# A change to a kernel

A Trainium2 kernel in Tile for eight cores. Each change is traced through the code before it is run; then its result is given, and at the end why.

## The inputs

From the reference program:

~~~python
kernel_name = 'mk_macaron_d1_jaxref_r8_a7a9cc'
~~~

The reference program's inputs, by name, type and shape, before any split over the cores:

~~~text
L0_attn_x: bfloat16 [8, 512, 128]
L0_attn_w_qkv: bfloat16 [192, 128]
L0_attn_w_proj: bfloat16 [128, 128]
L0_attn_q_gain: bfloat16 [16]
L0_ffn_router_w: bfloat16 [8, 128]
L0_ffn_rg: bfloat16 [8, 128, 512]
L0_ffn_ru: bfloat16 [8, 128, 512]
L0_ffn_rd: bfloat16 [8, 512, 128]
L0_ffn_sg: bfloat16 [128, 1024]
L0_ffn_su: bfloat16 [128, 1024]
L0_ffn_sd: bfloat16 [1024, 128]
~~~

## The kernel

This version passes the check below. Parts that the changes do not touch are left out, as marked.

~~~python
import numpy as np
import ml_dtypes
import concourse.bass as bass
from concourse import mybir
AF = mybir.ActivationFunctionType
ALU = mybir.AluOpType
AX = mybir.AxisListType
BF = mybir.dt.bfloat16
F16 = mybir.dt.float16
F32 = mybir.dt.float32
I32 = mybir.dt.int32
EPS = float(np.finfo(np.float32).eps)
GRP = [list(range(8))]
W = 64
CAP = 640.0
OFF = 1000.0
ASC = 1.0 / 64
GMAX = 21.0
def input_shard_spec():
    return {"L0_attn_x": (("core_a", "core_b", "hbm"), None, None)}
def bc(ap, axis, n):
    u = ap.unsqueeze(axis)
    shape = list(u.shape)
    shape[axis] = n
    return u.to_broadcast(shape)
def kernel(tc, ins, outs):
    nc = tc.nc
    V, A, G, T, S = nc.vector, nc.scalar, nc.gpsimd, nc.tensor, nc.sync
# ... lines 29 to 32 left out
    c16 = np.concatenate([np.eye(128), ut, np.ones((128, 128)), np.tile(np.arange(W)[None] - OFF, (128, 1)), ut - 1.0,
                          np.tile(np.arange(128)[None], (128, 1)), tok, np.tile(128.0 * np.arange(6)[None], (128, 1)),
                          np.tile((np.arange(16) > 0)[None], (128, 1))], 1).astype(np.float16)
# ... lines 36 to 39 left out
    tie = np.tile((-1e-30 * np.arange(8))[None], (128, 1))
# ... lines 41 to 43 left out
    c32 = np.concatenate([np.eye(128), cs, tie, selh, np.tile(640.0 * np.arange(8)[None], (128, 1))], 1).astype(np.float32)
# ... lines 45 to 48 left out
    with tc.sbuf_pool(name="w", bufs=1) as wp, tc.sbuf_pool(name="a", bufs=1) as ap, tc.sbuf_pool(name="s", bufs=2) as sp:
      if True:
        x0 = wp.tile([128, 4, 128], BF, name="x0")
        vpid = V.partition_id()
        dum = wp.tile([128, 1], F32, name="dum")
# ... lines 54 to 57 left out
        k16 = wp.tile([128, NC16], F16, name="k16")
        A.dma_start(out=k16[:, 0:384], in_=c16_d[:, 0:384])
        A.dma_start(out=k16[:, 384:NC16], in_=c16_d[:, 384:NC16])
        rw = wp.tile([8, 128], BF, name="rw")
        S.dma_start(out=rw[:], in_=ins["L0_ffn_router_w"][:, :])
        k32 = wp.tile([128, 212], F32, name="k32")
        A.dma_start(out=k32[:], in_=c32_d[:, :])
        tw = wp.tile([64, 5, 128], BF, name="tw")
        S.dma_start(out=tw[:, 0:3, :], in_=ins["L0_attn_w_qkv"].rearrange("(k p) h -> p k h", p=64))
        S.dma_start(out=tw[:, 3:5, :], in_=ins["L0_attn_w_proj"].rearrange("(k p) h -> p k h", p=64))
        sg = wp.tile([128, 1024], BF, name="sg")
        su = wp.tile([128, 1024], BF, name="su")
        sd = wp.tile([128, 8, 128], BF, name="sd")
# ... lines 71 to 73 left out
        gain_b = wp.tile([128, 16], BF, name="gain_b")
        S.dma_start(out=gain_b[:], in_=ins["L0_attn_q_gain"][:].unsqueeze(0).to_broadcast([128, 16]))
        pid = S.partition_id()
        rmask = wp.tile([128, 16], F32, name="rmask")
        S.dma_start(out=rmask[:], in_=tri_d[bass.ds(pid, 1), :].to_broadcast([128, 16]))
        eg = wp.tile([128, 1, 512], BF, name="eg")
        eu = wp.tile([128, 1, 512], BF, name="eu")
        ed = wp.tile([128, 4, 128], BF, name="ed")
# ... lines 82 to 84 left out
        rg = wp.tile([128, 8, 512], BF, name="rg")
        ru = wp.tile([128, 8, 512], BF, name="ru")
        rd = wp.tile([128, 8, 4, 128], BF, name="rd")
        def load_experts():
            for e in range(8):
                S.dma_start(out=rg[:, e], in_=ins["L0_ffn_rg"][e])
                S.dma_start(out=ru[:, e], in_=ins["L0_ffn_ru"][e])
                S.dma_start(out=rd[:, e], in_=ins["L0_ffn_rd"][e].rearrange("(p c) h -> p c h", c=4))
# ... lines 93 to 97 left out
        thr, rst = k16[:, o + 320:o + 326], k16[:, o + 326:o + 342]
        id16, u16, one16, iot = k16[:, 0:128], k16[:, 128:256], k16[:, 256:384], k16[:, 384:384 + W]
        QX = [ap.tile([128, 4, 128], F16, name="Q%d" % i) for i in range(2)]
        KS = [ap.tile([128, 4, 128], F16, name="K%d" % i) for i in range(2)]
# ... lines 102 to 105 left out
        va = ap.tile([128, 4, 4, 9], F16, name="va")
        G.memset(va[:], 1.0)
        rwT = wp.tile([128, 8], F32, name="rwT")
        rwb = wp.tile([128, 8], BF, name="rwb")
        rsum = wp.tile([128, 8], F32, name="rsum")
        idb = wp.tile([128, 128], BF, name="idb")
        V.tensor_copy(idb[:], id16)
        oneb = wp.tile([128, 128], BF, name="oneb")
        V.tensor_copy(oneb[:], one16)
        with tc.psum_pool(name="pp0", bufs=1) as pp0:
            pr = pp0.tile([128, 8], BF, name="pr", tag="m")
# ... lines 117 to 119 left out
            ps = pp0.tile([128, 8], F32, name="ps", tag="m2")
            T.matmul(ps[:], lhsT=oneb[:], rhs=rwb[:], start=True, stop=True)
            V.tensor_copy(rsum[:], ps[:])
        def rsqrt(v, n, iters, nm):
            *_, y = rsqrt_steps(v, n, iters, nm)
            return y
        def rsqrt_steps(v, n, iters, nm):
            y = sp.tile([128, n], F32, name="ry" + nm, tag="ry%d" % n)
            t = sp.tile([128, n], F32, name="rt" + nm, tag="rt%d" % n)
            u = sp.tile([128, n], F32, name="ru" + nm, tag="ru%d" % n)
# ... lines 130 to 142 left out
        def stats(x, nm, iters=3):
            st = sp.tile([128, 4, 6], F32, name="st" + nm, tag="st")
            mv = sp.tile([128, 4, 2], F32, name="mv" + nm, tag="mv")
            for j in range(4):
                V.bn_stats(st[:, j, :], x[:, j, :])
                V.bn_aggr(mv[:, j, :], st[:, j, :])
            vv = sp.tile([128, 8], F32, name="vv" + nm, tag="vv")
            V.tensor_scalar(vv[:, 0:4], mv[:, :, 1], 1e-5, None, ALU.add)
            V.tensor_scalar(vv[:, 4:8], mv[:, :, 1], 1.0 + EPS, EPS * 1e-5, ALU.mult, ALU.add)
            return mv, rsqrt(vv[:], 8, iters, nm)
        def centre(x, mv, nm):
            xc = sp.tile([128, 4, 128], F32, name="xc" + nm, tag="xc")
            for j in range(4):
                V.tensor_scalar(xc[:, j, :], x[:, j, :], mv[:, j, 0:1], None, ALU.subtract)
            return xc
        def ffn(x, y, nm, hi, mid=None):
            with tc.psum_pool(name="pg" + nm, bufs=2) as pg, tc.psum_pool(name="pu" + nm, bufs=2) as pu, \
                    tc.psum_pool(name="pacc" + nm, bufs=1) as pacc, tc.psum_pool(name="pm" + nm, bufs=3) as pm:
                ffn_body(x, y, nm, hi, pg, pu, pacc, pm, mid)
        def ffn_body(x, y, nm, hi, pg, pu, pacc, pm, mid):
            AD = BF if hi else F16
            asc = 1.0 if hi else ASC
            nt = 2 if hi else 1
            def small(n, shape, dt=F32):
                return sp.tile(shape, dt, name=n + nm, tag=n, bufs=1)
            mv, rs = stats(x, nm)
            xc = centre(x, mv, nm)
            xcT = sp.tile([128, 512], F32, name="xcT" + nm, tag="xcT", bufs=1)
            pt = pm.tile([128, 512], F32, name="pt" + nm, tag="m")
# ... lines 172 to 174 left out
            pl = pm.tile([128, 4, 8], F32, name="pl" + nm, tag="m")
            for j in range(4):
                T.matmul(pl[:, j, :], lhsT=xcT[:, 128 * j:128 * j + 128], rhs=rwT[:], start=True, stop=True)
            L = small("L", [128, 4, 8])
            V.tensor_tensor(L[:], pl[:], bc(tieb, 1, 4), ALU.add)
            hs = [sp.tile([128, 4, 128], F16, name="h%d" % k + nm, tag="h%d" % k, bufs=1) for k in range(nt)]
            if hi:
                h32 = sp.tile([128, 4, 128], F32, name="h32" + nm, tag="h32", bufs=1)
# ... lines 183 to 188 left out
            for k in range(nt):
                ph = pm.tile([128, 512], F16, name="ph%d" % k + nm, tag="m")
                for j in range(4):
                    T.transpose(ph[:, 128 * j:128 * j + 128], hs[k][:, j, :], id16)
                hTk = sp.tile([128, 512], F16, name="hT%d" % k + nm, tag="hT%d" % k, bufs=1)
                A.copy(hTk[:], ph[:])
# ... lines 195 to 202 left out
            V.tensor_reduce(m2[:], L2[:], axis=AX.X, op=ALU.max)
            mk = small("mk", [128, 4, 8], F16)
            V.tensor_tensor(mk[:], L[:], bc(m2[:], 2, 8), ALU.is_ge)
            pk = pm.tile([128, 96], F32, name="pk" + nm, tag="m")
            T.matmul(pk[:, 0:32], lhsT=one16, rhs=mk[:].rearrange("p j e -> p (j e)"), start=True, stop=True)
            T.matmul(pk[:, 32:64], lhsT=u16, rhs=mk[:].rearrange("p j e -> p (j e)"), start=True, stop=True)
            full = pk[:, 64:96].rearrange("p (a b e) -> p a b e", a=2, b=2)
            mk4 = mk[:].rearrange("p (a b) e -> p a b e", b=2)
            for b in range(2):
                T.matmul(full, lhsT=u16, rhs=bc(mk4[:, :, b, :], 2, 2), start=(b == 0), stop=False, skip_group_check=True)
            T.matmul(full[:, :, 1, :], lhsT=id16, rhs=mk4[:, :, 0, :], start=False, stop=False, skip_group_check=True)
            for b in range(2):
                T.matmul(full[:, 1, :, :], lhsT=one16, rhs=bc(mk4[:, 0, b, :], 1, 2), start=False, stop=(b == 1), skip_group_check=True)
            cnt = small("cnt", [128, 8])
            V.tensor_reduce(cnt[:], pk[:, 0:32].rearrange("p (j e) -> p e j", e=8), axis=AX.X, op=ALU.add)
            call = sp.tile([128, 8, 8], F32, name="call" + nm, tag="call" + nm, bufs=1)
# ... lines 219 to 222 left out
            rk = small("rk", [128, 4, 8], F16)
            V.scalar_tensor_tensor(rk[:].rearrange("p j e -> p (j e)"), mk[:].rearrange("p j e -> p (j e)"), -OFF, pk[:, 32:64], ALU.mult, ALU.add)
            flag = small("flag", [128, 1])
            V.tensor_reduce(flag[:], pk[:, 0:32], axis=AX.X, op=ALU.max)
# ... lines 227 to 230 left out
            acc = pacc.tile([128, 4, 128], F32, name="acc" + nm, tag="acc")
            uid = [0]
            def hidden(act, gT, N, wg, wu, cw):
                uid[0] += 1
                pgt = pg.tile([128, 512], F32, name="g%d" % uid[0] + nm, tag="g")
                put = pu.tile([128, 512], F32, name="u%d" % uid[0] + nm, tag="u")
# ... lines 237 to 240 left out
                sl = sp.tile([128, 512], F32 if hi else F16, name="sl%d" % uid[0] + nm, tag="sl")
                A.activation(sl[:], pgt[:], AF.Silu)
                if hi:
                    a32 = sp.tile([128, 512], F32, name="a32%d" % uid[0] + nm, tag="a32", bufs=3)
                    V.tensor_tensor(a32[:], put[:], sl[:], ALU.mult)
                    A.copy(act[0], a32[:])
                    (G if uid[0] % 2 else V).tensor_tensor(act[1], a32[:], act[0], ALU.subtract)
                else:
                    V.scalar_tensor_tensor(act[0], put[:], asc, sl[:], ALU.mult, ALU.mult)
            sgv, suv = (w[:].rearrange("p (m c) -> p c m", c=8) for w in (sg, su))
            acts = [sp.tile([128, 8, 512], AD, name="acts%d" % k + nm, tag="acts%d" % k, bufs=1) for k in range(nt)]
# ... lines 252 to 260 left out
            wd = small("wd", [128, 4, 8])
            V.tensor_tensor(wd[:], mk[:], bc(w2[:], 2, 8), ALU.mult)
            eqt = small("eqt", [128, 4, 8])
            V.tensor_tensor(eqt[:], eq[:], bc(th[:], 2, 8), ALU.mult)
# ... lines 265 to 274 left out
            for c in range(8):
                for j in range(4):
                    for k in range(nt):
                        T.matmul(acc[:, j, :], lhsT=acts[k][:, c, 128 * j:128 * j + 128], rhs=sd[:, c, :], start=(c == 0 and j == 0 and k == 0), stop=False, skip_group_check=True)
            def routed(ps, acc, first):
                n2 = nm + "p%d" % ps
                it = iot
                if ps:
                    it_t = sp.tile([128, W], F16, name="it" + n2, tag="it")
                    V.tensor_scalar(it_t[:], iot, float(W * ps), None, ALU.add)
                    it = it_t[:]
                hg = [sp.tile([128, 8, 4, W], F16, name="hg%d" % k + n2, tag="hg%d" % k, bufs=1) for k in range(nt)]
                ST = sp.tile([128, 4, 4, 128], F16, name="ST" + n2, tag="ST", bufs=1)
                ohs = []
                for j in range(4):
                    oh = sp.tile([128, 8, W], F16, name="oh" + n2, tag="oh%d" % j, bufs=1)
# ... lines 291 to 293 left out
                    for k in range(nt):
                        pd = pm.tile([128, 8, W], F32, name="pd" + n2, tag="m")
                        T.matmul(pd[:].rearrange("p e c -> p (e c)"), lhsT=hs[k][:, j, :], rhs=ohf, start=True, stop=True)
                        A.copy(hg[k][:, :, j, :], pd[:])
                for j in range(4):
                    pw = pm.tile([128, 4, 128], F16, name="pw" + n2, tag="m")
                    for q in range(4):
                        T.transpose(pw[:, q, :], ohs[j][:, 128 * q:128 * q + 128], id16)
                    A.copy(ST[:, j], pw[:])
                pws = pm.tile([128, 4, 4, 4], F32, name="pws" + n2, tag="m")
# ... lines 304 to 310 left out
                for q in range(4):
                    acs = []
                    for e in (2 * q, 2 * q + 1):
                        ac = [sp.tile([128, 4, 4 * W], AD, name="ac%d" % k + n2, tag="ac%d" % k, bufs=3) for k in range(nt)]
# ... lines 315 to 320 left out
                    pe = pm.tile([128, 4, 128], F32, name="pe" + n2, tag="m")
                    for j in range(4):
                        for c in range(4):
                            for k in range(nt):
                                for eo in range(2):
                                    T.matmul(pe[64 * eo:64 * eo + 64, j, :], lhsT=acs[eo][k][:, c, W * j:W * j + W], rhs=rd[:, 2 * q + eo, c, :], start=(j == 0 and c == 0 and k == 0), stop=(c == 3 and k == nt - 1), skip_group_check=True)
                    ev = [sp.tile([128, 4, 128], AD, name="eo%d" % k + n2, tag="eo%d" % k) for k in range(nt)]
                    if hi:
                        e32 = sp.tile([128, 4, 128], F32, name="e32" + n2, tag="e32")
# ... lines 330 to 334 left out
                    for j in range(4):
                        for k in range(nt):
                            T.matmul(acc[:, j, :], lhsT=ST[:, j, q, :], rhs=ev[k][:, j, :], start=(first and q == 0 and j == 0 and k == 0), stop=(q == 3 and k == nt - 1), skip_group_check=True)
            if mid:
                mid(pm)
            routed(0, acc, False)
            V.scalar_tensor_tensor(y[:], acc[:], 0.5 / asc, x[:], ALU.mult, ALU.add)
            fl = nc.values_load(flagi[0:1, 0:1], min_val=0, max_val=128)
            with tc.If(fl > W):
                acc2 = pacc.tile([128, 4, 128], F32, name="acc2" + nm, tag="acc")
                routed(1, acc2, True)
                V.scalar_tensor_tensor(y[:], acc2[:], 0.5 / asc, y[:], ALU.mult, ALU.add)
        i128r = wp.tile([128, 128, 8], F16, name="i128r")
        msk = wp.tile([128, 2, 128], BF, name="msk")
        w3 = tw[:].rearrange("p k (g c) -> p (k g) c", c=64)
        tab = ap.tile([64, 10, 64], F32, name="t_ab")
        tsc = ap.tile([64, 10], BF, name="t_sc")
        thp = ap.tile([64, 10], F32, name="t_thp")
        thn = ap.tile([64, 10], F32, name="t_thn")
        q1 = ap.tile([64, 10, 64], BF, name="t_q1")
        q2 = ap.tile([64, 10, 64], BF, name="t_q2")
        def tern_a():
            A.activation(tab[:], w3, AF.Abs)
        def tern_b():
            sm = ap.tile([64, 10], F32, name="t_sm")
            V.tensor_reduce(sm[:], tab[:], axis=AX.X, op=ALU.add)
            V.tensor_scalar(tsc[:], sm[:], 1.0 / 64, None, ALU.mult)
            V.tensor_scalar(tsc[:], tsc[:], float(np.float32(ml_dtypes.bfloat16(1e-8))), None, ALU.max)
            V.tensor_scalar(thp[:], tsc[:], 0.501953125, None, ALU.mult)
            V.tensor_scalar(thn[:], tsc[:], -0.501953125, None, ALU.mult)
        def tern_c():
            V.tensor_tensor(q1[:], w3, bc(thp[:], 2, 64), ALU.is_gt)
            V.tensor_tensor(q2[:], w3, bc(thn[:], 2, 64), ALU.is_lt)
        def tern_d():
            G.tensor_tensor(q1[:], q1[:], q2[:], ALU.subtract)
            G.tensor_tensor(q1[:], q1[:], bc(tsc[:], 2, 64), ALU.mult)
            G.tensor_tensor(q1[:], q1[:], w3, ALU.subtract)
            G.tensor_tensor(q1[:], q1[:], w3, ALU.add)
        def tern_e(pm):
            pt = pm.tile([128, 320], BF, name="t_pt", tag="m")
            q1v = q1[:].rearrange("p (k g) c -> p k (g c)", g=2)
            for k in range(5):
                T.transpose(pt[:, 64 * k:64 * k + 64], q1v[:, k, :], idb[0:64, 0:64])
            wT = wp.tile([128, 320], BF, name="wT")
            A.copy(wT[:], pt[:])
            return wT
        hd = nc.dram_tensor("hd", [8, 128, 1024], F16)
        ed_d = nc.dram_tensor("ed_d", [8, 5, 128, 128], F32)
        def gather(out, table, idx):
            G.indirect_dma_start(out=out, out_offset=None, in_=table, in_offset=bass.IndirectOffsetOnAxis(ap=idx, axis=0))
        def ffn_ep(x, y):
            with tc.psum_pool(name="epg", bufs=2) as pg, tc.psum_pool(name="epu", bufs=2) as pu, \
                    tc.psum_pool(name="epacc", bufs=1) as pacc, tc.psum_pool(name="epm", bufs=3) as pm:
                ET = mybir.EngineType
                with tc.manual_schedule(engines={ET.PE, ET.Activation, ET.DVE, ET.Pool}):
                    ffn_ep_body(x, y, pg, pu, pacc, pm)
        def ffn_ep_body(x, y, pg, pu, pacc, pm):
            nm = "E"
            def small(n, shape, dt=F32):
                return sp.tile(shape, dt, name=n + nm, tag=n + nm, bufs=1)
            xT = sp.tile([128, 512], BF, name="xT" + nm, tag="xT", bufs=1)
            pt = pm.tile([128, 512], BF, name="pt" + nm, tag="m")
            for j in range(4):
                T.transpose(pt[:, 128 * j:128 * j + 128], x[:, j, :], idb[:])
            A.copy(xT[:], pt[:])
            tern_a()
            pl = pm.tile([128, 4, 8], F32, name="pl" + nm, tag="m")
            for j in range(4):
                T.matmul(pl[:, j, :], lhsT=xT[:, 128 * j:128 * j + 128], rhs=rwb[:], start=True, stop=True)
            st = small("st", [128, 4, 6])
            mv = small("mv", [128, 4, 2])
            for j in range(4):
                V.bn_stats(st[:, j, :], x[:, j, :])
            for j in range(4):
                V.bn_aggr(mv[:, j, :], st[:, j, :])
            vv = small("vv", [128, 8])
            V.tensor_scalar(vv[:, 0:4], mv[:, :, 1], 1e-5, None, ALU.add)
            V.tensor_scalar(vv[:, 4:8], mv[:, :, 1], 1.0 + EPS, EPS * 1e-5, ALU.mult, ALU.add)
            ms = small("ms", [128, 4, 8])
            V.tensor_tensor(ms[:], bc(mv[:, :, 0], 2, 8), bc(rsum[:], 1, 4), ALU.mult)
            steps = rsqrt_steps(vv[:], 8, 3, nm)
            next(steps)
            V.tensor_tensor(ms[:], bc(tieb, 1, 4), ms[:], ALU.subtract)
            next(steps)
            L = small("L", [128, 4, 8])
            V.tensor_tensor(L[:], pl[:], ms[:], ALU.add)
            next(steps)
            m1 = small("m1", [128, 4])
            V.tensor_reduce(m1[:], L[:], axis=AX.X, op=ALU.max)
            next(steps)
            eq = small("eq", [128, 4, 8])
            V.tensor_tensor(eq[:], L[:], bc(m1[:], 2, 8), ALU.is_equal)
            next(steps)
            L2 = small("L2", [128, 4, 8])
            V.scalar_tensor_tensor(L2[:], eq[:], -1e30, L[:], ALU.mult, ALU.add)
            next(steps)
            m2 = small("m2", [128, 4])
            V.tensor_reduce(m2[:], L2[:], axis=AX.X, op=ALU.max)
            next(steps)
            mk = small("mk", [128, 4, 8], F16)
            V.tensor_tensor(mk[:], L[:], bc(m2[:], 2, 8), ALU.is_ge)
            *_, rs = steps
            mall = small("mall", [128, 8, 32], F16)
            hx = small("hx", [128, 4, 2, 128], F16)
            with tc.collective(replica_groups=GRP, shared_outs=[mall[:], hd[:, :, :]], sems=2) as cc:
                rm, rh = cc.sems
                inc = cc.remote_dma_broadcast_einops(mall[:], mk[:].rearrange("p j e -> p (j e)"), remote_sem=rm, repeat="R p f -> S p R f")
                h32 = small("h32", [128, 4, 128])
                for j in range(4):
                    V.tensor_scalar(h32[:, j, :], x[:, j, :], mv[:, j, 0:1], rs[:, j:j + 1], ALU.subtract, ALU.mult)
                A.copy(hx[:, :, 0, :], h32[:])
                V.tensor_tensor(hx[:, :, 1, :], h32[:], hx[:, :, 0, :], ALU.subtract)
                inc2 = cc.remote_dma_broadcast_einops(hd[:, :, :], hx[:].rearrange("p j k c -> p (j k c)"), remote_sem=rh, repeat="R p f -> S R p f")
                V.tensor_copy(i128r[:], bc(i128, 2, 8))
                cc.wait_inc(rm, inc, acquire=[mall[:]])
                cc.wait_inc(rh, inc2, acquire=[hd[:, :, :]])
            hT = []
            for k in range(2):
                ph = pm.tile([128, 512], F16, name="ph%d" % k + nm, tag="m")
                for j in range(4):
                    T.transpose(ph[:, 128 * j:128 * j + 128], hx[:, j, k, :], id16)
                hTk = sp.tile([128, 512], F16, name="hT%d" % k + nm, tag="hT%d" % k, bufs=1)
                A.copy(hTk[:], ph[:])
                hT.append(hTk)
            def gate_up(i, gT, N, wg, wu, cw):
                pgt = pg.tile([128, 512], F32, name="g" + i + nm, tag="g")
                put = pu.tile([128, 512], F32, name="u" + i + nm, tag="u")
                for dst, w in ((pgt, wg), (put, wu)):
                    for c in range(cw):
                        for k in range(2):
                            T.matmul(dst[:, N * c:N * c + N], lhsT=w(c), rhs=gT[k], start=(k == 0), stop=(k == 1))
                return pgt, put
            def product(i, gu, act, eng):
                sl = sp.tile([128, 512], F32, name="sl" + i + nm, tag="sl")
                A.activation(sl[:], gu[0][:], AF.Silu)
                a32 = sp.tile([128, 512], F32, name="a32" + i + nm, tag="a32", bufs=3)
                V.tensor_tensor(a32[:], gu[1][:], sl[:], ALU.mult)
                def split():
                    A.copy(act[0], a32[:])
                    eng.tensor_tensor(act[1], a32[:], act[0], ALU.subtract)
                return split
            sgv, suv = (w[:].rearrange("p (m c) -> p c m", c=8) for w in (sg, su))
            acts = [sp.tile([128, 8, 512], BF, name="acts%d" % k + nm, tag="acts%d" % k, bufs=1) for k in range(2)]
            def shared_gu(c):
                return gate_up("s%d" % c, [h[:] for h in hT], 512, lambda _: sgv[:, c, :], lambda _: suv[:, c, :], 1)
            def shared_prod(c, gu, eng):
                return product("s%d" % c, gu, [acts[k][:, c, :] for k in range(2)], eng)
            me = small("me", [128, 16, 2], F16)
            V.tensor_copy(me[:].rearrange("p t b -> p (t b)").unsqueeze(2), mall[:].rearrange("p r (j e) -> p (r j) e", e=8)[:, :, bass.ds(vpid, 1)])
            M2 = small("M2", [128, 16], F16)
            V.tensor_tensor(M2[:], me[:, :, 0], me[:, :, 1], ALU.add)
            Ci = small("Ci", [128, 16], F16)
            V.tensor_tensor_scan(Ci[:], one16[:, 0:16], M2[:], 0.0, ALU.mult, ALU.add)
            mt = small("mt", [128, 32, 2], F16)
            V.tensor_tensor(mt[:], tokc, bc(me[:].rearrange("p t b -> p (t b)"), 2, 2), ALU.mult)
            pr = pm.tile([128, 16, 2], F32, name="pr" + nm, tag="m")
            T.matmul(pr[:], lhsT=um1, rhs=bc(M2[:], 2, 2), start=True, stop=False, skip_group_check=True)
            T.matmul(pr[:, :, 1], lhsT=id16, rhs=me[:, :, 0], start=False, stop=False, skip_group_check=True)
            T.matmul(pr[:], lhsT=one16, rhs=bc(Ci[:], 2, 2), start=False, stop=True, skip_group_check=True)
            gu = shared_gu(0)
            gu1 = shared_gu(1)
            rk = small("rk", [128, 32], F16)
            V.tensor_copy(rk[:], pr[:].rearrange("p t b -> p (t b)"))
            ge = small("ge", [128, 32, 6], F16)
            V.tensor_tensor(ge[:], bc(rk[:], 2, 6), bc(thr, 1, 32), ALU.is_ge)
            hs_ = small("hs_", [128, 32], F16)
            with nc.allow_low_precision("small integers"):
                V.tensor_reduce(hs_[:], ge[:, :, 1:6], axis=AX.X, op=ALU.add)
            lo = small("lo", [128, 32], F16)
            V.scalar_tensor_tensor(lo[:], hs_[:], -128.0, rk[:], ALU.mult, ALU.add)
            shared_prod(0, gu, G)()
            Bs = [sp.tile([128, 128, 8], F16, name="B%d" % q + nm, tag="B%d" % q, bufs=1) for q in range(4)]
            def onehot(q):
                V.tensor_tensor(Bs[q][:], i128r[:], bc(lo[:, 8 * q:8 * q + 8], 1, 128), ALU.is_equal)
            onehot(0)
            gd = small("gd", [128, 32, 5], F16)
            V.tensor_tensor(gd[:], ge[:, :, 0:5], ge[:, :, 1:6], ALU.subtract)
            AV = small("AV", [128, 32, 2, 5], F16)
            V.tensor_tensor(AV[:], bc(gd[:], 2, 2), bc(mt[:], 3, 5), ALU.mult)
            pi = pm.tile([128, 2, 5], F32, name="pi" + nm, tag="m")
            for q in range(4):
                if q:
                    onehot(q)
                for t in range(8):
                    T.matmul(pi[:].rearrange("p c h -> p (c h)"), lhsT=Bs[q][:, :, t], rhs=AV[:, 8 * q + t].rearrange("p c h -> p (c h)"), start=(q == 0 and t == 0), stop=(q == 3 and t == 7), skip_group_check=True)
            acc = pacc.tile([128, 4, 128], F32, name="acc" + nm, tag="acc")
            def warm(n):
                for _ in range(n):
                    T.matmul(acc[:].rearrange("p j h -> p (j h)"), lhsT=id16, rhs=hT[0][:], start=True, stop=True, skip_group_check=True)
            gu2 = shared_gu(2)
            warm(5)
            idx = small("idx", [128, 5], I32)
            pis = small("pis", [128, 2, 5])
            V.tensor_copy(pis[:], pi[:])
            V.scalar_tensor_tensor(idx[:], pis[:, 1, :], 512.0, pis[:, 0, :], ALU.mult, ALU.add)
            V.tensor_copy(rg[:, 0, 0:2], idx[:, 0:2])
            load_experts()
            gx = [sp.tile([128, 256], F16, name="gx%d" % t, tag="gx%d" % t, bufs=1) for t in range(5)]
            for t in range(5):
                gather(gx[t][:], hd.rearrange("r p (j c) -> (r p j) c", c=256), idx[:, t:t + 1])
            split1 = shared_prod(1, gu1, V)
            split2 = shared_prod(2, gu2, V)
            split1()
            split2()
            tern_b()
            for i in range(2):
                V.tensor_tensor(msk[:, i, :], u16, id16, ALU.add)
            mr = small("mr", [128, 8, 32], F16)
            V.tensor_tensor(mr[:], mall[:], bc(rmask[:, 0:8], 2, 32), ALU.mult)
            mb = small("mb", [128, 8], F16)
            with nc.allow_low_precision("small integers"):
                V.tensor_reduce(mb[:], mr[:].rearrange("p r (j e) -> p e (r j)", e=8), axis=AX.X, op=ALU.add)
            pf = pm.tile([128, 4, 8], F32, name="pf" + nm, tag="m")
            full = pf[:].rearrange("p (a b) e -> p a b e", a=2)
            mk4 = mk[:].rearrange("p (a b) e -> p a b e", b=2)
            for b in range(2):
                T.matmul(full, lhsT=u16, rhs=bc(mk4[:, :, b, :], 2, 2), start=(b == 0), stop=False, skip_group_check=True)
            T.matmul(full[:, :, 1, :], lhsT=id16, rhs=mk4[:, :, 0, :], start=False, stop=False, skip_group_check=True)
            for b in range(2):
                T.matmul(full[:, 1, :, :], lhsT=one16, rhs=bc(mk4[:, 0, b, :], 1, 2), start=False, stop=False, skip_group_check=True)
            T.matmul(pf[:], lhsT=one16, rhs=bc(mb[:], 1, 4), start=False, stop=True, skip_group_check=True)
            egv, euv = (w[:, 0].rearrange("p (m c) -> p c m", c=4) for w in (eg, eu))
            eo = small("eo", [128, 5, 128])
            gTs, gus, acs, splits = {}, {}, {}, {}
            def stage_t(t):
                ph = pm.tile([128, 2, 128], F16, name="phg%d" % t + nm, tag="m")
                for k in range(2):
                    T.transpose(ph[:, k, :], gx[t][:, 128 * k:128 * k + 128], id16)
                gTs[t] = sp.tile([128, 2, 128], F16, name="gT%d" % t, tag="gT", bufs=3)
                V.tensor_copy(gTs[t][:], ph[:])
            def stage_g(t):
                gus[t] = gate_up("e%d" % t, [gTs[t][:, k, :] for k in range(2)], 128, lambda c: egv[:, c, :], lambda c: euv[:, c, :], 4)
            def stage_p(t):
                acs[t] = [sp.tile([128, 4, 128], BF, name="ace%d%d" % (k, t), tag="ac%d" % k, bufs=3) for k in range(2)]
                splits[t] = product("e%d" % t, gus[t], [a[:].rearrange("p c t -> p (c t)") for a in acs[t]], V)
            def stage_e(t):
                pe = pm.tile([128, 128], F32, name="pe%d" % t + nm, tag="m")
                for k in range(2):
                    for c in range(4):
                        T.matmul(pe[:], lhsT=acs[t][k][:, c, :], rhs=ed[:, c, :], start=(c == 0 and k == 0), stop=(c == 3 and k == 1))
                A.copy(eo[:, t, :], pe[:])
            def shared_down(c):
                for j in range(4):
                    for k in range(2):
                        T.matmul(acc[:, j, :], lhsT=acts[k][:, c, 128 * j:128 * j + 128], rhs=sd[:, c, :], start=(c == 0 and j == 0 and k == 0), stop=(c == 7 and k == 1), skip_group_check=True)
            with tc.collective(replica_groups=GRP, shared_outs=[ed_d[:, :, :, :]], sems=3) as cc:
                incs = []
                def send(t0, t1):
                    incs.append(cc.remote_dma_broadcast_einops(ed_d[:, t0:t1], eo[:, t0:t1, :], remote_sem=cc.sems[len(incs)], repeat="R p t f -> S R t p f", exact_deps=True))
                stage_t(0)
                stage_t(1)
                stage_g(0)
                stage_p(0)
                stage_t(2)
                stage_g(1)
                stage_p(1)
                splits[0]()
                stage_t(3)
                stage_g(2)
                stage_p(2)
                splits[1]()
                stage_e(0)
                stage_t(4)
                stage_g(3)
                stage_p(3)
                splits[2]()
                stage_e(1)
                send(0, 2)
                stage_g(4)
                stage_p(4)
                splits[3]()
                stage_e(2)
                shared_down(0)
                splits[4]()
                stage_e(3)
                send(2, 4)
                shared_down(1)
                gu = shared_gu(3)
                stage_e(4)
                send(4, 5)
                fr_ = small("fr_", [128, 4, 8])
                V.tensor_copy(fr_[:], pf[:])
                vs = small("vs", [128, 4, 2, 8])
                val = small("val", [128, 4, 8])
                V.scalar_tensor_tensor(val[:], fr_[:], CAP - 1, bc(e640, 1, 4), ALU.min, ALU.add)
                eq2 = small("eq2", [128, 4, 8])
                V.tensor_tensor(eq2[:], mk[:], eq[:], ALU.subtract)
                V.tensor_tensor(vs[:, :, 0, :], val[:], eq[:], ALU.mult)
                V.tensor_tensor(vs[:, :, 1, :], val[:], eq2[:], ALU.mult)
                vr2 = small("vr2", [128, 8])
                V.tensor_reduce(vr2[:], vs[:].rearrange("p j k e -> p (j k) e"), axis=AX.X, op=ALU.add)
                ri = small("ri", [128, 8], I32)
                V.tensor_copy(ri[:], vr2[:])
                tern_c()
                for i in range(3):
                    cc.wait_inc(cc.sems[i], incs[i], acquire=[ed_d[:, (0, 2, 4)[i]:(2, 4, 5)[i]]])
            rb = [sp.tile([128, 128], F32, name="rb%d" % i, tag="rb%d" % i, bufs=1) for i in range(8)]
            for i in range(8):
                gather(rb[i][:], ed_d.rearrange("r t p c -> (r t p) c"), ri[:, i:i + 1])
            tern_d()
            split = shared_prod(3, gu, V)
            for c in (4, 5, 6, 7):
                gu = shared_gu(c)
                nxt = shared_prod(c, gu, V)
                split()
                shared_down(c - 2)
                split = nxt
            split()
            for c in (6, 7):
                shared_down(c)
            dd = small("dd", [128, 4])
            V.tensor_tensor(dd[:], m2[:], m1[:], ALU.subtract)
            V.tensor_tensor(dd[:], dd[:], rs[:, 4:8], ALU.mult)
            th = small("th", [128, 4])
            A.activation(th[:], dd[:], AF.Tanh, scale=0.5)
            w12 = small("w12", [128, 4, 2])
            V.tensor_scalar(w12[:, :, 0], th[:], -0.25, 0.25, ALU.mult, ALU.add)
            V.tensor_scalar(w12[:, :, 1], th[:], 0.25, 0.25, ALU.mult, ALU.add)
            V.scalar_tensor_tensor(vs[:, :, 0, :], fr_[:], CAP, eq[:], ALU.is_lt, ALU.mult)
            V.scalar_tensor_tensor(vs[:, :, 1, :], fr_[:], CAP, eq2[:], ALU.is_lt, ALU.mult)
            ok = small("ok", [128, 8])
            V.tensor_reduce(ok[:], vs[:].rearrange("p j k e -> p (j k) e"), axis=AX.X, op=ALU.add)
            V.tensor_tensor(w12[:], w12[:], ok[:].rearrange("p (j k) -> p j k", k=2), ALU.mult)
            ys = small("ys", [128, 4, 128])
            V.scalar_tensor_tensor(ys[:], acc[:], 0.5, x[:], ALU.mult, ALU.add)
            for j in range(4):
                V.scalar_tensor_tensor(ys[:, j, :], rb[2 * j][:], w12[:, j, 0:1], ys[:, j, :], ALU.mult, ALU.add)
                V.scalar_tensor_tensor(y[:, j, :], rb[2 * j + 1][:], w12[:, j, 1:2], ys[:, j, :], ALU.mult, ALU.add)
        def attn(x, y):
            A.activation(dum[:], k32[:, 0:1], AF.Exp)
            with tc.psum_pool(name="pgu", bufs=1) as pgu, tc.psum_pool(name="pm", bufs=4) as pm:
                QT, KT = attn_prep(x, pgu, pm)
            with tc.psum_pool(name="psc", bufs=3) as psc, tc.psum_pool(name="pacc", bufs=2) as pacc:
                attn_body(x, y, QT, KT, psc, pacc)
        def attn_prep(x, pgu, pm):
            gains = ap.tile([128, 16], F32, name="gains")
            V.tensor_scalar(gains[:], gain_b[:], float(1.0 / np.sqrt(np.float32(8))), None, ALU.mult)
            gm = ap.tile([128, 1], F32, name="gm")
            V.tensor_reduce(gm[:], gain_b[:], axis=AX.X, op=ALU.max, apply_absolute_value=True)
            V.tensor_scalar(gm[:], gm[:], GMAX, None, ALU.is_gt)
            gmi = ap.tile([128, 1], I32, name="gmi")
            V.tensor_copy(gmi[:], gm[:])
            mv, rs = stats(x, "a", 2)
            h16 = ap.tile([128, 4, 128], F16, name="h16a")
            for j in range(4):
                V.tensor_scalar(h16[:, j, :], x[:, j, :], mv[:, j, 0:1], rs[:, j:j + 1], ALU.subtract, ALU.mult)
            ph = pm.tile([128, 512], F16, name="pha", tag="m")
            for j in range(4):
                T.transpose(ph[:, 128 * j:128 * j + 128], h16[:, j, :], id16)
            hT = ap.tile([128, 512], F16, name="hTa")
            A.copy(hT[:].rearrange("p (a q b) -> p a b q", a=2, b=2), ph[:].rearrange("p (a b q) -> p a b q", a=2, b=2))
            wTs.append(tern_e(pm))
            pq = pgu.tile([128, 2, 512], F32, name="pqkv", tag="gu")
            for i in range(4):
                T.matmul(pq[:, i // 2, 192 * (i % 2):192 * (i % 2) + 192], lhsT=hT[:, 128 * i:128 * i + 128], rhs=wTs[0][:, 0:192], start=True, stop=True)
            qkv = ap.tile([128, 4, 192], F32, name="qkv")
            A.copy(qkv[:].rearrange("p (a b) c -> p a (b c)", a=2), pq[:, :, 0:384])
            sq = ap.tile([128, 4, 160], F32, name="sq")
            A.activation(sq[:], qkv[:, :, 0:160], AF.Square)
            ss = ap.tile([128, 80], F32, name="ss")
            V.tensor_reduce(ss[:], sq[:].rearrange("p i (h d) -> p (i h) d", d=8), axis=AX.X, op=ALU.add)
            V.tensor_scalar(ss[:], ss[:], 1.0 / 8, EPS, ALU.mult, ALU.add)
            rr = rsqrt(ss[:], 80, 2, "qk")[:].rearrange("p (i h) -> p i h", i=4)
            V.tensor_tensor(rr[:, :, 0:16], rr[:, :, 0:16], bc(gains[:], 1, 4), ALU.mult)
            V.tensor_copy(va[:, :, :, 0:8], qkv[:, :, 160:192].rearrange("p i (g d) -> p i g d", d=8))
            qv = qkv[:].rearrange("p i (h d) -> p i h d", d=8)
            for n, lo, hi in (("k", 16, 20), ("q", 0, 16)):
                nh = hi - lo
                qn = ap.tile([128, 4, nh, 8], F32, name=n + "n")
                V.tensor_tensor(qn[:], qv[:, :, lo:hi, :], bc(rr[:, :, lo:hi], 3, 8), ALU.mult)
                t1 = ap.tile([128, 4, nh, 8], F32, name=n + "t1")
                V.tensor_tensor(t1[:], qn[:], bc(cst[:, :, 0:8], 2, nh), ALU.mult)
                t2 = ap.tile([128, 4, nh, 8], F32, name=n + "t2")
                V.tensor_tensor(t2[:, :, :, 0:4], qn[:, :, :, 4:8], bc(cst[:, :, 8:12], 2, nh), ALU.mult)
                V.tensor_tensor(t2[:, :, :, 4:8], qn[:, :, :, 0:4], bc(cst[:, :, 12:16], 2, nh), ALU.mult)
                if n == "q":
                    t1v = t1[:].rearrange("p i (g X s) d -> p (i g) X s d", X=2, s=2)
# ... lines 712 to 719 left out
            def tr(src, nm):
                p = pm.tile([128, 512], F16, name="ptr" + nm, tag="m")
                for i in range(4):
                    T.transpose(p[:, 128 * i:128 * i + 128], src[:, i, :], id16)
                return p
            KT = [ap.tile([128, 512], F16, name="KT%d" % s) for s in range(2)]
            QT = [ap.tile([128, 512], F16, name="QT%d" % s) for s in range(2)]
# ... lines 727 to 731 left out
            with tc.If(big > 0):
                for X in range(2):
                    for g in range(4):
                        for s in range(2):
                            for i in range(4):
                                n = 128 * i + 128
                                pf = pm.tile([128, 512], F32, name="pfb", tag="m")
                                T.matmul(pf[:, 0:n], lhsT=QT[X][32 * g:32 * g + 32, 128 * i:n], rhs=KT[s][32 * g:32 * g + 32, 0:n], start=True, stop=True, tile_position=(32 * g, 0))
                                fb = sp.tile([128, 512], F32, name="fb", tag="fb")
                                V.tensor_copy(fb[:, 0:n], pf[:, 0:n])
                                G.affine_select(fb[:, n - 128:n], fb[:, n - 128:n], [[-1, 128]], ALU.is_ge, -1e30, base=0, channel_multiplier=1)
                                V.tensor_reduce(QX[X][:, i, 32 * g + 9 * s + 8:32 * g + 9 * s + 9], fb[:, 0:n], axis=AX.X, op=ALU.max, negate=True)
# ... lines 744 to 746 left out
        def attn_body(x, y, QT, KT, psc, pacc):
            wT = wTs[0]
            yp = [pacc.tile([128, 2, 16, 9], F32, name="yp%d" % a, tag="acc") for a in range(2)]
            started = [False, False]
            units = [(X, gp, kt, ss_) for X in range(2) for gp in range(2)
                     for kt, ss_ in ((0, (0,)), (0, (1,)), (1, (0,)), (1, (1,)), (2, (0, 1)), (3, (0, 1)))]
            def scores(X, gp, kt, ss_):
                N = 512 - 128 * kt
                sc = psc.tile([128, 2, 512], F32, name="sc", tag="gu")
                for si, s in enumerate(ss_):
                    for gi in range(2):
                        g = 2 * gp + gi
                        T.matmul(sc[:, gi, si * N:si * N + N], lhsT=KT[s][32 * g:32 * g + 32, 128 * kt:128 * kt + 128], rhs=QT[X][32 * g:32 * g + 32, 128 * kt:512], start=True, stop=True, tile_position=(32 * g, 0))
                return sc
            ahead = [scores(*u) for u in units[:2]]
            for n, (X, gp, kt, ss_) in enumerate(units):
                N = 512 - 128 * kt
                ns = len(ss_)
                sc = ahead.pop(0)
                P = sp.tile([128, 2, 512], BF, name="P", tag="P", bufs=4)
                A.activation(P[:, :, 0:ns * N], sc[:, :, 0:ns * N], AF.Exp)
                Pv = P[:, :, 0:ns * N].rearrange("p g (s n) -> p g s n", s=ns)
                for si, s in enumerate(ss_):
                    V.tensor_tensor(Pv[:, :, si, 0:128], Pv[:, :, si, 0:128], msk[:], ALU.mult)
                if n + 2 < len(units):
                    ahead.append(scores(*units[n + 2]))
                for si, s in enumerate(ss_):
                    for gi in range(2):
                        g = 2 * gp + gi
                        h = 4 * g + 2 * X + s
                        for qt in range(kt, 4):
                            a = qt // 2
                            T.matmul(yp[a][:, qt % 2, h, :], lhsT=Pv[:, gi, si, 128 * (qt - kt):128 * (qt - kt) + 128], rhs=va[:, kt, g, :], start=not started[a], stop=(kt == qt), skip_group_check=True)
                            started[a] = True
            A.activation(dum[:], k32[:, 0:1], AF.Silu)
            yn = ap.tile([128, 4, 128], F16, name="yn")
            for a in range(2):
                rc = sp.tile([128, 2, 16], F32, name="rc", tag="rc")
# ... lines 785 to 787 left out
            py = psc.tile([128, 512], F16, name="py", tag="gu")
            for i in range(4):
                T.transpose(py[:, 128 * i:128 * i + 128], yn[:, i, :], id16)
            yT = ap.tile([128, 512], F16, name="yT")
            V.tensor_copy(yT[:], py[:])
            ysq = ap.tile([128, 512], F16, name="ysq")
            A.activation(ysq[:], py[:], AF.Square)
            pss = psc.tile([128, 4], F32, name="pss", tag="gu")
            pp = psc.tile([128, 4, 128], F32, name="pp", tag="gu")
            yv = yT[:].rearrange("p (a q b) -> p a b q", a=2, b=2)
            sv = ysq[:].rearrange("p (a q b) -> p a b q", a=2, b=2)
            for j in range(4):
                T.matmul(pss[:, j:j + 1], lhsT=sv[:, j // 2, j % 2, :], rhs=one16[:, 0:1], start=True, stop=True)
                T.matmul(pp[:, j, :], lhsT=yv[:, j // 2, j % 2, :], rhs=wT[:, 192:320], start=True, stop=True)
            vr = ap.tile([128, 4], F32, name="vr")
# ... lines 803 to 806 left out
        x1 = ap.tile([128, 4, 128], F32, name="x1")
        x2 = ap.tile([128, 4, 128], F32, name="x2")
        x3 = ap.tile([128, 4, 128], BF, name="x3")
        every = ap.tile([128, 8, 512], BF, name="every")
        wTs = []
        ffn_ep(x0, x1)
        attn(x1, x2)
        ffn(x2, x3, "g", False)
        with tc.collective(replica_groups=GRP, shared_outs=[every[:]], sems=1) as cc:
            (recv,) = cc.sems
# ... lines 817 to 821 left out
~~~

## The check

Each version is built for the chip and then run in the instruction-level simulator with its race detector on. The run must end, and the outputs must be finite and agree with the reference within bounds. A version can fail by a data race, a semaphore race, a deadlock, NaN or inf, wrong values, a read of memory that it has not written, or a refusal by the build. The simulator fills memory that was never written with NaN and refuses most reads of bytes that still belong to an earlier tile. Tile gives a tile its slot at its first write; tiles of one tag take their slots in the order in which the code first writes them, while other ready work may be reordered; a deadlock over slots is found when the kernel is built. The race detector takes semaphore waits and drains, with what follows from them, as order. Queue order serves between TensorE's matmuls and transposes, except in the row-tile case below; on another engine it does not order a compute instruction's write after an earlier compute instruction's read, whatever the distance. It also counts as data races, when nothing orders them, two engines on one PSUM bank and 32-partition quadrant, reads included; two matmuls from different row tiles of one tiling mode into one bank and quadrant; and two Pool instructions in which different Q7 cores both read or both write the same 16 partitions, the cores being counted from each operand's start partition. A wait on an engine's compute instruction covers its earlier compute instructions. Most reads of SBUF or PSUM bytes last written under another tensor's name are refused, padding included.

## Change 1, to the kernel above

~~~diff
--- before.py
+++ after.py
@@ -522,7 +522,7 @@
                 for _ in range(n):
                     T.matmul(acc[:].rearrange("p j h -> p (j h)"), lhsT=id16, rhs=hT[0][:], start=True, stop=True, skip_group_check=True)
             gu2 = shared_gu(2)
-            warm(5)
+            warm(6)
             idx = small("idx", [128, 5], I32)
             pis = small("pis", [128, 2, 5])
             V.tensor_copy(pis[:], pi[:])
@@ -534,25 +534,12 @@
                 gather(gx[t][:], hd.rearrange("r p (j c) -> (r p j) c", c=256), idx[:, t:t + 1])
             split1 = shared_prod(1, gu1, V)
             split2 = shared_prod(2, gu2, V)
-            split1()
-            split2()
-            tern_b()
-            for i in range(2):
-                V.tensor_tensor(msk[:, i, :], u16, id16, ALU.add)
             mr = small("mr", [128, 8, 32], F16)
             V.tensor_tensor(mr[:], mall[:], bc(rmask[:, 0:8], 2, 32), ALU.mult)
             mb = small("mb", [128, 8], F16)
             with nc.allow_low_precision("small integers"):
                 V.tensor_reduce(mb[:], mr[:].rearrange("p r (j e) -> p e (r j)", e=8), axis=AX.X, op=ALU.add)
-            pf = pm.tile([128, 4, 8], F32, name="pf" + nm, tag="m")
-            full = pf[:].rearrange("p (a b) e -> p a b e", a=2)
-            mk4 = mk[:].rearrange("p (a b) e -> p a b e", b=2)
-            for b in range(2):
-                T.matmul(full, lhsT=u16, rhs=bc(mk4[:, :, b, :], 2, 2), start=(b == 0), stop=False, skip_group_check=True)
-            T.matmul(full[:, :, 1, :], lhsT=id16, rhs=mk4[:, :, 0, :], start=False, stop=False, skip_group_check=True)
-            for b in range(2):
-                T.matmul(full[:, 1, :, :], lhsT=one16, rhs=bc(mk4[:, 0, b, :], 1, 2), start=False, stop=False, skip_group_check=True)
-            T.matmul(pf[:], lhsT=one16, rhs=bc(mb[:], 1, 4), start=False, stop=True, skip_group_check=True)
+            tern_b()
             egv, euv = (w[:, 0].rearrange("p (m c) -> p c m", c=4) for w in (eg, eu))
             eo = small("eo", [128, 5, 128])
             gTs, gus, acs, splits = {}, {}, {}, {}
@@ -587,12 +574,23 @@
                 stage_p(0)
                 stage_t(2)
                 stage_g(1)
+                pf = pm.tile([128, 4, 8], F32, name="pf" + nm, tag="m")
+                full = pf[:].rearrange("p (a b) e -> p a b e", a=2)
+                mk4 = mk[:].rearrange("p (a b) e -> p a b e", b=2)
+                for b in range(2):
+                    T.matmul(full, lhsT=u16, rhs=bc(mk4[:, :, b, :], 2, 2), start=(b == 0), stop=False, skip_group_check=True)
+                T.matmul(full[:, :, 1, :], lhsT=id16, rhs=mk4[:, :, 0, :], start=False, stop=False, skip_group_check=True)
+                for b in range(2):
+                    T.matmul(full[:, 1, :, :], lhsT=one16, rhs=bc(mk4[:, 0, b, :], 1, 2), start=False, stop=False, skip_group_check=True)
+                T.matmul(pf[:], lhsT=one16, rhs=bc(mb[:], 1, 4), start=False, stop=True, skip_group_check=True)
                 stage_p(1)
                 splits[0]()
+                split1()
                 stage_t(3)
                 stage_g(2)
                 stage_p(2)
                 splits[1]()
+                split2()
                 stage_e(0)
                 stage_t(4)
                 stage_g(3)
@@ -626,6 +624,8 @@
                 ri = small("ri", [128, 8], I32)
                 V.tensor_copy(ri[:], vr2[:])
                 tern_c()
+                for i in range(2):
+                    V.tensor_tensor(msk[:, i, :], u16, id16, ALU.add)
                 for i in range(3):
                     cc.wait_inc(cc.sems[i], incs[i], acquire=[ed_d[:, (0, 2, 4)[i]:(2, 4, 5)[i]]])
             rb = [sp.tile([128, 128], F32, name="rb%d" % i, tag="rb%d" % i, bufs=1) for i in range(8)]
~~~

### Trace

1. The hunks, in order.
- `warm(5)` becomes `warm(6)`: one more matmul into `acc` (pool `epacc`, one bank).
- `split1()`, `split2()`, `tern_b()` and the `msk` loop leave their place after `split2 = shared_prod(2, gu2, V)`. The `mr`/`mb` lines move up with them, and `tern_b()` returns after `mb`. The `pf` block leaves too.
- The `pf` block (pool `epm`, tag "m", bufs 2D-wide bank slot, 3 slots) reappears after `stage_g(1)`.
- `split1()` reappears after `splits[0]()`, and `split2()` after `splits[1]()`. They touch tag "a32" (3 slots) and `acts[0..1][:, 1..2, :]`.
- The `msk` loop reappears after `tern_c()`.

2. `warm(6)`. Each warm matmul is `start=True, stop=True` on `acc`, lhsT `id16`, rhs `hT[0][:]`, both written long before. TensorE alone writes the bank until the final `ys` line reads it. Does the extra matmul disturb the shared sum? `shared_down(0)` opens with `start=(c == 0 and j == 0 and k == 0)`, which clears the written-bits of the whole bank, as the Trainium skill's PSUM page states, so later columns overwrite. The warm values disappear; this closes.

3. `pf` and its slots. Tag "m" of `pm` has 3 slots. First writes around the place: `pr`, `pi`, `phg0`, `phg1`, `phg2`, `pf`, `phg3`, `pe0`, and so on. `pr` is last read by `V.tensor_copy(rk[:], ...)` and `pi` by `V.tensor_copy(pis[:], pi[:])`, both earlier. Each `phg` is read by the `V.tensor_copy(gTs[t][:], ph[:])` in its own `stage_t`. So when `pf` is written, at most `phg` tiles with an already issued reader hold slots. From there `pf` lives until `V.tensor_copy(fr_[:], pf[:])`, which leaves two slots for `phg3`, `pe0`, `phg4`, `pe1` to `pe4`, each read at once. No cycle here.

4. `pf` operands. `mk` and `mb` are written earlier by V; `mb` is now reduced before `pf` is written. The start flag is on the first matmul, which covers all 32 columns; the others accumulate. The other TensorE groups open meanwhile are in other banks. The result is unchanged.

5. `tern_b` and `msk`. `tern_b` reads `tab`, written by `tern_a()` on Activation, and its `thp`/`thn` still precede `tern_c()`. `msk` is read first in `attn_body`, by `V.tensor_tensor(Pv[...], ..., msk[:], ALU.mult)`, after the whole of `ffn_ep`. Its inputs `u16` and `id16` are constants. Both moves are harmless.

6. The delayed splits and tag "a32". `product` does
`a32 = sp.tile([128, 512], F32, ..., tag="a32", bufs=3)`
`V.tensor_tensor(a32[:], gu[1][:], sl[:], ALU.mult)`
and only the returned `split` reads the tile: `A.copy(act[0], a32[:])` and then `eng.tensor_tensor(act[1], a32[:], act[0], ALU.subtract)`. A slot is therefore released only when both reads of `split` are done. How many of these tiles are open at once now?

7. Counting by hand, before the change:
- s0 written, and split at once through `shared_prod(0, gu, G)()`: 0 open.
- s1, s2 written: 2 open. `split1()`, `split2()`: 0 open.
- `stage_p(0)`: e0, 1 open. `stage_p(1)`: e1, 2 open. `splits[0]()`: 1 open.
- `stage_p(2)`: 2, `splits[1]()`: 1, and so on to e4. Three slots are enough.

8. The same count after the change:
- s0 written and split: 0 open, all three slots free once G and Activation have read it.
- s1 written: 1 open. s2 written: 2 open. Neither split is issued.
- `stage_p(0)`: e0 takes the last slot, 3 open (s1, s2, e0).
- `stage_t(2)`, `stage_g(1)` and the `pf` matmuls issue no split.
- `stage_p(1)`: e1 needs a fourth slot. Open are s1, whose `split1()` comes after `splits[0]()`; s2, whose `split2()` comes after `splits[1]()`; and e0, whose `splits[0]()` is the line after `stage_p(1)`.

9. Can one of the three be released before the write of e1? The first candidate is e0. Its release needs `A.copy(act[0], a32[:])` and the subtract; `stage_p` passes `V` as `eng`, so the subtract is on V. `split1` and `split2` were also made with `V`. The write of e1 is `V.tensor_tensor(a32[:], ...)`, on V as well, and it stands earlier in the code than all three subtracts.

10. Could the scheduler pull a subtract ahead? The body runs under `with tc.manual_schedule(engines={ET.PE, ET.Activation, ET.DVE, ET.Pool})`, and DVE is in the set, so V's stream keeps the written order there. The e1 multiply waits for a slot; the subtracts that free a slot sit behind it on the same in-order queue. That is a cycle: e1 write → release of s1, s2 or e0 → V subtract → after the e1 write. It does not depend on which slot is chosen, since all three are held alike, and a slot deadlock is found at the build.

11. Remaining places, had the order gone on. `acts[k][:, 1, :]` is read by `shared_down(1)` and `acts[k][:, 2, :]` by `shared_down(2)` later, both after the moved splits. Tag "sl" (2 slots) is read by the multiply that directly follows in `product`, so it adds no open tile except through the stalled e1. `pg` and `pu` keep two slots: gu1 and gu2 are consumed by the multiplies that did not move, so `gate_up` for e0 and e1 finds them free.

12. Weighing. The `warm`, `pf`, `tern_b` and `msk` moves close. The "a32" count of four open tiles on three slots is certain on every order that the manual schedule permits. The one reservation is step 10's reading that `manual_schedule` fixes V's order; were V free to reorder, the subtract of e0 could go first. The forecast is a deadlock over slots, met when the kernel is built, at the a32 multiply of `stage_p(1)`.

Verdict before the run: it deadlocks (chance of passing: 6 in 100).

### Result

The version deadlocked.

~~~text
concourse.bass_interp.DeadlockException: Deadlock detected!
Tile a32e1E_521 (needed by I-522, InstTensorTensor from kernel.py::471) is waiting for a slot of tag 'a32' of pool 's' (bufs=3); all of that tag's slots are held by a32e0E_485, a32s1E_434, a32s2E_438.
If the tiles on a line above must be live at the same time, raise bufs= for their tag or give some of them another tag.
Core 0, ins I-524, InstTensorTensor from kernel.py::474 deadlocked waiting for instruction I-522, InstTensorTensor from kernel.py::471 to start in instruction I-524
Core 0, ins I-526, InstTensorTensor from kernel.py::474 deadlocked waiting for instruction I-524, InstTensorTensor from kernel.py::474 to start in instruction I-526
Core 0, ins I-531, InstTensorCopy from kernel.py::551 deadlocked waiting for instruction I-526, InstTensorTensor from kernel.py::474 to start in instruction I-531
Core 0, ins I-555, InstTensorTensor from kernel.py::471 deadlocked waiting for instruction I-531, InstTensorCopy from kernel.py::551 to start in instruction I-555
Core 0, ins I-555, InstTensorTensor from kernel.py::471 deadlocked waiting for instruction I-522, InstTensorTensor from kernel.py::471 to start in instruction I-555
Core 0, ins I-556, InstTensorCopy from kernel.py::473 deadlocked waiting for instruction I-522, InstTensorTensor from kernel.py::471 to complete in instruction I-556
Core 0, ins I-557, InstTensorTensor from kernel.py::474 deadlocked waiting for instruction I-556, InstTensorCopy from kernel.py::473 to complete in instruction I-557
Core 0, ins I-557, InstTensorTensor from kernel.py::474 deadlocked waiting for instruction I-522, InstTensorTensor from kernel.py::471 to complete in instruction I-557
Core 0, ins I-557, InstTensorTensor from kernel.py::474 deadlock
~~~

## Trying a fix

Steps 8 to 10 found it: a32e1E_521, written by I-522, waits on slots held by a32e0E_485, a32s1E_434 and a32s2E_438. A repair must free one before `stage_p(1)`. Moving only `split1()` ahead keeps both shared splits inside the expert stages and adds no SBUF.

~~~diff
--- before.py
+++ after.py
@@ -584,7 +584,7 @@
                     T.matmul(full[:, 1, :, :], lhsT=one16, rhs=bc(mk4[:, 0, b, :], 1, 2), start=False, stop=False, skip_group_check=True)
                 T.matmul(pf[:], lhsT=one16, rhs=bc(mb[:], 1, 4), start=False, stop=True, skip_group_check=True)
+                split1()
                 stage_p(1)
                 splits[0]()
-                split1()
                 stage_t(3)
                 stage_g(2)
~~~

With s1 split first, e1 makes s2, e0 and e1 open. `splits[0]()` leaves two, e2 makes three, and `splits[1]()` with `split2()` leaves one; later stages reach two. Three slots suffice, and every releasing subtract precedes the write that needs it. No tile is added. The remaining risk is a second fault hidden by the deadlock, in the moved `pf` block or its bank slots, but its readers and slots also count out. Chance of passing: 93 in 100.

The patched version passed the check.

The run confirms that the patched version passes the check; it was not run on a chip. The patch cures the fault: the same three slots now serve e1, without added memory. It gives up the placing of `split1()` behind the e1 multiply and `splits[0]()`; `split2()` keeps its new place. "A repair must free one before `stage_p(1)`" is too strong: a fourth slot would also break the cycle.

## Why change 1 failed

A tile of a tag with `bufs=3` can be first written only when fewer than three earlier ones are open, and if three are open and every release that would free a slot stands behind that write on an engine kept in order, none of them comes. The slot count is set in `product`, the order by `tc.manual_schedule` with `ET.DVE` in its set. Before the change `split1()` and `split2()` stood ahead of `stage_p(0)`, so at most two tiles were open after each multiply.

On a chip. The build stops while the instructions are being ordered, so no program exists and nothing reaches a chip.

The trace in hindsight. The forecast of a deadlock was right, and steps 8 to 10 decided it. Step 10's open doubt, whether `manual_schedule` fixes V's order, is settled by I-524, a subtract by its line, waiting for I-522, the stalled multiply, to start. The pass of the patched version agrees: only the place of `split1()` differs.

Step 1 is wrong that the `mr`/`mb` lines move up with the others: they are unchanged context in the diff, and come earlier only because the lines before them left.

Step 2's bank-wide clear rests on the Trainium skill's PSUM page.

To carry over. When a change delays the last reader of a tile whose tag has few slots, count the open tiles at each later first write of that tag, and check whether the freeing instruction stands behind that write, on the same engine with fixed order or through waits on work that does.
